# A change to a kernel

A Trainium2 kernel in Tile. Each change is traced through the code before it is run; then its result is given, and at the end why.

## The inputs

From the reference program:

~~~python
kernel_name = 'mk_decoder_preln_d1_seqx_r2_2b562a'
~~~

The reference program's inputs, by name, type and shape:

~~~text
x: float32 [2, 2048, 512]
ctx_1024: float32 [2, 128, 512]
mask_SxS2_bk0: bool [2048, 128]
L0_attn_w_fc: float32 [512, 512]
L0_attn_w_proj: float32 [512, 512]
L0_attn_ln_g: float32 [512]
L0_attn_ln_b: float32 [512]
L0_xattn_Wq: float32 [512, 1024]
L0_xattn_Wk: float32 [512, 1024]
L0_xattn_Wv: float32 [512, 1024]
L0_xattn_Wo: float32 [1024, 512]
L0_ffn_gate_w: float32 [512, 32]
L0_ffn_shared_gate_w: float32 [512, 1024]
L0_ffn_shared_up_w: float32 [512, 1024]
L0_ffn_shared_down_w: float32 [1024, 512]
L0_ffn_routed_gate_w: float32 [32, 512, 1024]
L0_ffn_routed_up_w: float32 [32, 512, 1024]
L0_ffn_routed_down_w: float32 [32, 1024, 512]
~~~

## The kernel

This version passes the check below. Parts that the changes do not touch are left out, as marked.

~~~python
import concourse.bass as bass
import concourse.tile as tile
from concourse import mybir
from contextlib import ExitStack, contextmanager
from itertools import chain, cycle
from concourse.bass import ds
F32 = mybir.dt.float32
FR = mybir.dt.float32r
BF = mybir.dt.bfloat16
I32 = mybir.dt.int32
U32 = mybir.dt.uint32
U8 = mybir.dt.uint8
A = mybir.AluOpType
AF = mybir.ActivationFunctionType
AX = mybir.AxisListType
EN = mybir.EngineType
PSUM = bass.MemoryType.PSUM
DRAM = bass.MemoryType.DRAM
T = 4096
C = 512
E = 32
FI = 1024
EPS = 1e-5
FLT_MAX = 3.4028234663852886e38
CAP = [448, 384] + [256] * 5 + [192] * 4 + [128] * 13 + [64] * 8
BLOCKS = [-(-c // 128) for c in CAP]
BASE = [sum(BLOCKS[:r]) for r in range(E)]
NB = sum(BLOCKS)
NOV = 64
NBLK = NB + NOV
PAIRS = 3
def f32(ap):
    return ap.bitcast(F32)
class Ctx:
    SLOTS = {"A": 8, "B": 8, "C": 6, "D": 6, "E": 4, "F": 8, "G": 4, "H": 3, "I": 2, "J": 2, "K": 2}
    def __init__(self, tc, stack):
        self.tc, self.nc = tc, tc.nc
        enter = stack.enter_context
        self.c = enter(tc.tile_pool(name="c", bufs=1))
        self.sm = enter(tc.tile_pool(name="sm", bufs=3))
        self.raw = enter(tc.tile_pool(name="raw", bufs=6))
        self.W = enter(tc.tile_pool(name="W", bufs=45))
        self.a = enter(tc.tile_pool(name="a", bufs=1))
        self.ps = enter(tc.tile_pool(name="ps", bufs=2, space=PSUM))
    def tile(self, tag, name, dt=F32, shape=(128, 512)):
        return self.a.tile(list(shape), dt, name=name, tag=tag, bufs=self.SLOTS[tag])
    def piece(self, name, shape=(128, 512)):
        return self.W.tile(list(shape), FR, name=name, tag="W")
    def bank(self, tag, name, shape=(128, 512)):
        return self.ps.tile(list(shape), F32, name=name, tag=tag)
    def small(self, name, n=1, dt=F32, bufs=3):
        return self.sm.tile([128, n], dt, name=name, tag=name, bufs=bufs)
    def after(self, *instructions):
        stack = ExitStack()
        for i in instructions:
            stack.enter_context(self.tc.issue_after(i.ins))
        return stack
@contextmanager
def later(g, n):
    g.tc.cur_priority += n
    yield
    g.tc.cur_priority -= n
def split(g, hi, lo, src, lo_engine=None, hi_engine=None):
    if isinstance(lo_engine, cycle):
        lo_engine = next(lo_engine)
    if hi_engine is None:
        g.nc.scalar.copy(hi, src)
    else:
        hi_engine.tensor_copy(hi, src)
    (lo_engine or g.nc.vector).tensor_tensor(lo, src, f32(hi), A.subtract)
def split_steps(g, dram, hi, lo, lo_engine=None):
    for k in range(len(hi)):
        at = 0
        for h, l in zip(hi[k], lo[k]):
            n = h.shape[-1]
            raw = g.raw.tile([128, n], F32, name="raw", tag="raw")
            g.nc.sync.dma_start(raw[:], dram[k * 128:(k + 1) * 128, at:at + n])
            split(g, h, l, raw[:], lo_engine)
            at += n
        if at > 256 or k % 2:
            yield
def weight_steps(g, dram, nk, width, name, lo_engine=None):
    hi, lo = ([[g.piece(name + z)[:] for _ in range(width // 512)] for _ in range(nk)] for z in "hl")
    yield from split_steps(g, dram, hi, lo, lo_engine)
    return hi, lo
def part(w, k, c):
    return w[k][c // 4][:, c % 4 * 128:c % 4 * 128 + 128]
def run(steps):
    try:
        while True:
            next(steps)
    except StopIteration as end:
        return end.value
def rstd(g, var, n, name):
    nc = g.nc
    ve, r0, t, r = (g.small(name + z, n) for z in ("v", "p", "t", "r"))
    nc.vector.tensor_scalar(ve[:], var, EPS, None, A.add)
    g.pow = nc.gpsimd.tensor_tensor(r0[:], ve[:], g.mhalf[:, 0:n], A.pow)
    nc.vector.scalar_tensor_tensor(t[:], r0[:], -0.5, ve[:], A.mult, A.mult)
    nc.vector.tensor_tensor(t[:], t[:], r0[:], A.mult)
    nc.vector.scalar_tensor_tensor(r[:], t[:], 1.5, r0[:], A.add, A.mult)
    return r
def ln_stats(g, xs, name):
    nc = g.nc
    n = len(xs)
    mv = g.sm.tile([128, n, 2], F32, name=name + "m", tag=name + "m")
    for i, x in enumerate(xs):
        s6 = g.small(name + "s", 6)
        nc.vector.bn_stats(s6[:], x)
        nc.vector.bn_aggr(mv[:, i, :], s6[:])
        yield
    return mv, rstd(g, mv[:, :, 1], n, name)
def normalise(g, out, x, mv, rs, i):
    return g.nc.vector.tensor_scalar(out, x, mv[:, i, 0:1], rs[:, i:i + 1], A.subtract, A.mult)
def three(terms):
    (wh, wl), (xh, xl) = terms
    return (wl, xh), (wh, xl), (wh, xh)
def context_steps(g, ctxT, wk, wv, wq, wo, kst, vst):
    nc = g.nc
    pool = nc.gpsimd
# ... lines 121 to 162 left out
def stage0(g, x, wfcT, wpT, lnT, x1, background):
    nc = g.nc
    NT = T // 512
    LAG = 7
    gb = g.c.tile([128, 2, 4], F32, name="gb")
# ... lines 168 to 170 left out
    def prep(t):
        rows = [slice(t * 512 + s * 128, t * 512 + s * 128 + 128) for s in range(4)]
        xt = [g.tile("G", "xt") for _ in rows]
# ... lines 174 to 176 left out
        mv = g.sm.tile([128, 4, 2], F32, name="am", tag="am")
# ... lines 178 to 182 left out
        ve, r0, tt, rs, of = (g.small("a" + z, 8) for z in "vptro")
# ... lines 184 to 195 left out
        for i, v in enumerate(xt):
            y = g.tile("C", "y")
# ... lines 198 to 212 left out
    def prep_head(t, h):
        pt = g.bank("P4", "pt")
        for s in range(4):
            nc.tensor.transpose(pt[:, s * 128:(s + 1) * 128], ys[t][s][:, h * 128:(h + 1) * 128], g.ident)
        g.q = nc.scalar.activation(pt[:], pt[:], AF.Identity, bias=gb[:, 1, h:h + 1], scale=gb[:, 0, h:h + 1])
        qh, ql = g.tile("E", "qh", FR), g.tile("F", "ql", FR)
        split(g, qh[:], ql[:], pt[:])
        qs[t, h] = (qh, ql)
    run(prep(0))
    steps = weight_steps(g, wfcT, 4, 512, "kw", cycle((nc.vector, nc.gpsimd)))
# ... lines 223 to 230 left out
    def av(t, h, kt):
# ... lines 232 to 240 left out
        oT[h] = g.tile("D", "oT")
# ... lines 242 to 244 left out
        for s in range(4):
            rows = x1[t * 512 + s * 128:t * 512 + s * 128 + 128, :]
            b = g.tile("IJ"[s % 2] if t < NT - 1 else "G", "b")
# ... lines 248 to 253 left out
    steps = [(t, h, kt) for t in range(NT) for h in range(4) for kt in range(16)]
    marks = []
    for i, (t, h, kt) in enumerate(steps):
# ... lines 257 to 273 left out
        if i >= LAG:
            av(*steps[i - LAG])
        r = g.tile("K", "rl")
        m0 = nc.scalar.activation(r[:], s[:], AF.Relu)
        apart = i % 8 in (1, 3, 5, 6, 7)
        p = g.tile("H", "p") if apart else s
        m1 = nc.vector.tensor_tensor(p[:], s[:], r[:], A.mult)
        marks = [m0, m1]
        if (t, h, kt) == (NT - 1, 2, 0):
            g.marks = marks
        ph, pl = g.tile("A", "ph", FR), g.tile("B", "pl", FR)
        split(g, ph[:], pl[:], p[:], nc.gpsimd if apart else None, nc.vector if i % 8 == 2 else None)
        P[t, h, kt] = (ph, pl)
    run(background)
    for st in steps[len(steps) - LAG:]:
        av(*st)
def place(t):
    at = t // 4 * 4 + t % 2 * 2 + t % 4 // 2
    return slice(at * 256, at * 256 + 256)
def stage1(g, x1, mask, kst, vst, gate, x2, zT, zF, xs, ef, background):
    nc = g.nc
    NT = T // 256
    yT, Q, PP, PT, V, Z = {}, {}, {}, {}, {}, {}
    def transposed(rows, name, tags="BBEF", banks=("P4", "P4")):
        hi, lo = [], []
        for c in range(2):
            pt = g.bank(banks[c], "tr", (128, 2, 256))
            for k in range(2):
                for s in range(2):
                    nc.tensor.transpose(pt[:, k, s * 128:(s + 1) * 128], rows[s][:, (2 * c + k) * 128:(2 * c + k + 1) * 128], g.ident)
            hi.append(g.tile(tags[c], name + "h", FR, (128, 2, 256)))
            lo.append(g.tile(tags[2 + c], name + "l", FR, (128, 2, 256)))
            split(g, hi[c][:], lo[c][:], pt[:])
        return hi, lo
    def prep(t):
        xt = []
        for s in range(2):
            v = g.raw.tile([128, 512], F32, name="xt", tag="raw")
            nc.sync.dma_start(v[:], x1[t * 256 + s * 128:t * 256 + s * 128 + 128, :])
            xt.append(v)
        mk = g.a.tile([128, 2, 128], U8, name="mk", tag="mk", bufs=2)
# ... lines 315 to 320 left out
        m = g.a.tile([128, 2, 128], F32, name="m", tag="m", bufs=2)
# ... lines 322 to 329 left out
    gw = g.tile("C", "gw", FR, (128, 4, 2 * E))
    graw = g.raw.tile([128, 4, E], F32, name="graw", tag="raw")
    nc.sync.dma_start(graw[:], gate)
    split(g, gw[:, :, 0:E], gw[:, :, E:2 * E], graw[:])
    def load_k(b, q4):
        for p in (2 * q4, 2 * q4 + 1):
            nc.sync.dma_start(f32(kt[p][:]), kst[b, :, p, :, :])
    def load_v(b, q4):
        nc.sync.dma_start(f32(vt[q4][:]), vst[b, :, 2 * q4:2 * q4 + 2, :, :])
# ... lines 339 to 341 left out
    def queries(t, q4):
        hi, lo, m = yT[t]
# ... lines 344 to 351 left out
        qh, ql = g.tile("J", "qh", FR, (128, 2, 256)), g.tile("K", "ql", FR, (128, 2, 256))
        split(g, qh[:], ql[:], o[:])
        Q[t, q4] = (qh, ql)
    def scores(t, q4):
# ... lines 356 to 358 left out
        for s in range(2):
# ... lines 360 to 364 left out
            e = g.tile("A", "e")
# ... lines 366 to 380 left out
    def turn(t, q4):
        e = PP.pop((t, q4))
        PT[t, q4] = []
        for i in range(2):
            pt = g.bank("P4", "pt", (128, 2, 256))
            for h in range(2):
                for s in range(2):
                    hs = slice((2 * i + h) * 128, (2 * i + h + 1) * 128)
                    nc.tensor.transpose(pt[:, h, s * 128:(s + 1) * 128], e[s][:, hs], g.ident)
            p2 = g.tile("HB"[i], "ph", FR, (128, 2, 256)), g.tile("IA"[i], "pl", FR, (128, 2, 256))
            split(g, p2[0][:], p2[1][:], pt[:])
            PT[t, q4].append(p2)
    def values(t, q4, h):
        p2 = PT[t, q4]
        if h == 0:
            V[t, q4] = g.raw.tile([128, 2, 256], F32, name="v", tag="raw")
        v = V[t, q4]
        av = g.bank("P2", "av", (128, 2, 256))
        for i in range(2):
            for n, x_ in enumerate(p2[i][::-1]):
                nc.tensor.matmul(av[:, i, :], vt[q4][:, i, h, :], x_[:, h, :], start=n == 0, stop=n == 1)
        at, other = slice(64 * h, 64 * h + 64), slice(64 - 64 * h, 128 - 64 * h)
        nc.scalar.copy(v[at], av[other])
        nc.vector.tensor_tensor(v[at], av[at], v[at], A.add)
        if h == 0:
            return
        del PT[t, q4]
        vh, vl = g.tile("C", "vh", FR, (128, 2, 256)), g.tile("D", "vl", FR, (128, 2, 256))
        split(g, vh[:], vl[:], v[:], nc.gpsimd)
        V[t, q4] = (vh, vl)
    def outputs(t, q4):
        if q4 == 0:
            Z[t] = [g.bank("P1", "wo") for _ in range(2)]
        v2 = V.pop((t, q4))
        for s in range(2):
            for i in range(2):
                p = 2 * q4 + i
                for n, (w, y) in enumerate(three((wo2, v2))):
                    nc.tensor.matmul(Z[t][s][:], y[:, i, s * 128:(s + 1) * 128], w[p][0], start=p == 0 and n == 0, stop=p == 7 and n == 2)
    def finish(t):
        z = []
        rows = [slice(t * 256 + s * 128, t * 256 + s * 128 + 128) for s in range(2)]
        for s in range(2):
            v = g.tile("G", "xr")
            nc.sync.dma_start(v[:], x1[rows[s], :])
            z.append(v)
        yield
        for s, o in enumerate(Z.pop(t)):
            nc.vector.tensor_tensor(z[s][:], o[:], z[s][:], A.add)
            nc.sync.dma_start(x2[rows[s], :], z[s][:])
        yield
        mv, rs = run(ln_stats(g, [v[:] for v in z], "b"))
        for i, v in enumerate(z):
            normalise(g, v[:], v[:], mv, rs, i)
        yield
        z2 = transposed(z, "z", "BBEF" if t < NT - 2 else "JJKK")
        for i in range(2):
            for c in range(2):
                nc.sync.dma_start(zT[i, :, 2 * c:2 * c + 2, place(t)], f32(z2[i][c][:]))
        with later(g, 40):
            for c in range(2):
                v = g.tile("F", "zf", F32, (128, 2, 256))
                nc.gpsimd.tensor_tensor(v[:], f32(z2[0][c][:]), f32(z2[1][c][:]), A.add)
                nc.sync.dma_start(zF[:, 2 * c:2 * c + 2, place(t)], v[:])
        yield
        lt = g.bank("P4", "lt", (2 * E, 256))
# ... lines 447 to 451 left out
        ls = g.a.tile([2 * E, 256], F32, name="ls", tag="ls", bufs=1)
# ... lines 453 to 457 left out
        l = g.sm.tile([128, 2, E], F32, name="l", tag="l", bufs=2)
        nc.vector.tensor_copy(l[:], lg[:, :, E:2 * E])
        nc.vector.tensor_tensor(l[:], lg[:, :, 0:E], l[:], A.add)
        m8 = g.sm.tile([128, 2, 8], F32, name="m8", tag="m8")
        i8 = g.sm.tile([128, 2, 8], U32, name="i8", tag="i8")
        for s in range(2):
            nc.vector.max(m8[:, s, :], l[:, s, :])
            nc.vector.max_index(i8[:, s, :], m8[:, s, :], l[:, s, :])
        nc.vector.tensor_copy(ef[:, 2 * t:2 * t + 2], i8[:, :, 0])
        sg = g.small("sg", 2)
        nc.scalar.activation(sg[:], m8[:, :, 0], AF.Exp, scale=-1.0)
        nc.vector.tensor_scalar(sg[:], sg[:], 1.0, None, A.add)
        nc.vector.reciprocal(sg[:], sg[:])
        for s in range(2):
            nc.scalar.activation(z[s][:], z[s][:], AF.Copy, scale=sg[:, s:s + 1])
            nc.sync.dma_start(xs[rows[s], :], z[s][:])
    steps = [(t, q4) for t in range(NT) for q4 in range(4)]
    pre, post = {}, {}
    def at(i):
        return steps[i] if 0 <= i < len(steps) else None
    def go(d, k, make):
        if 0 <= k < NT:
            if k not in d:
                d[k] = make(k)
            next(d[k], None)
    for _ in range(2):
        go(pre, 1, prep)
    queries(0, 0)
    for i in range(4 * NT + 12):
        if at(i):
            scores(*at(i))
            if at(i)[0] == NT // 2 - 1:
                load_k(1, i % 4)
        if at(i - 2):
            turn(*at(i - 2))
        if at(i - 3):
            values(*at(i - 3), 0)
        if at(i + 1):
            queries(*at(i + 1))
        if at(i - 5):
            outputs(*at(i - 5))
        if at(i - 3):
            values(*at(i - 3), 1)
            if at(i - 3)[0] == NT // 2 - 1:
                load_v(1, at(i - 3)[1])
        if i % 4 != 1:
            go(pre, (i + 2) // 4 + 1, prep)
        for after in (7, 8, 8, 9, 10, 11):
            if i >= after and (i - after) % 4 == 0:
                go(post, (i - after) // 4, finish)
        for _ in range({4 * NT - 2: 5, 4 * NT - 1: 3, 4 * NT: 2}.get(i, i > 4 * NT)):
            next(background, None)
    run(background)
def bc(ap, axis, n):
    k = ap.shape[-1]
    return ap.unsqueeze(axis).to_broadcast([128, n, k] if axis == 1 else [128, k, n])
def route(g, ef, tab, tri, ids, plan, idx):
    nc = g.nc
    V = nc.vector
    room = []
    def small(name, dt=F32, n=E):
        if not room or room[-1][1] + n > 512:
            room.append([g.W.tile([128, 512], F32, name="small", tag="W"), 0])
        v, at = room[-1]
        room[-1][1] += n
        return v[:, at:at + n].bitcast(dt)
    def big(name, tag="K"):
        return g.tile(tag, "R_" + name, BF, (128, E, E))
    def table(name, a, b, op, c=None, op2=None, tag="K"):
        w = big(name, tag)
        V.tensor_tensor(w[:], a, b, op)
        if c is not None:
            V.tensor_tensor(w[:], w[:], c, op2)
        return w
    def total(out, w):
        V.tensor_reduce(out, w, AX.X, A.add)
    consts = g.a.tile([128, 256], F32, name="consts", tag="m", bufs=2)
# ... lines 535 to 537 left out
    tri32 = g.tile("K", "tri32", F32, (128, 256))
    nc.sync.dma_start(tri32[:], tri)
    trib = g.tile("K", "trib", BF, (128, 256))
# ... lines 541 to 543 left out
    pos, cnt = ([g.W.tile([128, 16, E], F32, name=n, tag="W") for _ in range(2)] for n in ("pos", "cnt"))
# ... lines 545 to 595 left out
    for hf in range(2):
# ... lines 597 to 599 left out
        sel = g.tile("K", "sel", F32, (128, 16, E))
        past = g.tile("K", "past", F32, (128, 16, E))
# ... lines 602 to 614 left out
    pi, hi = small("pi", I32), small("hi", I32)
# ... lines 616 to 633 left out
PRODUCTS = {1: (0, "A11", "B11"), 2: (0, "A12", "B21"), 3: (2, "S4", "B22"), 4: (1, "A22", "T4"),
            5: (2, "S1", "T1"), 6: (1, "S2", "T2"), 7: (1, "S3", "T3")}
TURN = (1, 6, 5, 7, 2, 4, 3)
INPUTS = {"A11": "EEEE", "S2": "FFFF", "S1": "FFFF", "S3": "AAAA", "A12": "AAAA", "A22": "BBBB", "S4": "BBBB"}
def sums(g, zF, G, out):
    nc = g.nc
    for n in "1234":
        out["S" + n] = []
    for j in range(2):
        a = {}
        for half in range(2):
            for c in range(2):
                a[half, c] = v = g.W.tile([128, 512], F32, name="zs", tag="W")
                at = G * 1024 + half * 512
                nc.sync.dma_start(v[:], zF[:, 2 * c + j, at:at + 512])
        yield
        s3, s1, s2, s4 = a[1, 0], a[1, 1], a[0, 0], a[0, 1]
        nc.gpsimd.tensor_tensor(s1[:], s1[:], s3[:], A.add)
        nc.gpsimd.tensor_tensor(s3[:], s2[:], s3[:], A.subtract)
        yield
        nc.gpsimd.tensor_tensor(s2[:], s1[:], s2[:], A.subtract)
        nc.gpsimd.tensor_tensor(s4[:], s4[:], s2[:], A.subtract)
        for n, v in zip("1234", (s1, s2, s3, s4)):
            out["S" + n].append(v)
        yield
def shared_weights(g, sgu, p, w, engines):
    nc = g.nc
    engines = cycle(engines)
    def load(src):
        v = g.raw.tile([128, 512], F32, name="raw", tag="raw")
        nc.sync.dma_start(v[:], src)
        return v
    def put(name, v):
        w[name] = g.piece("swh"), g.piece("swl")
        split(g, w[name][0][:], w[name][1][:], v[:], next(engines))
    def minus(out, x, y):
        nc.gpsimd.tensor_tensor(out[:], x[:], y[:], A.subtract)
    b11 = load(sgu[p, 0])
    put("B11", b11)
    yield
    b12, b22 = load(sgu[p, 1]), load(sgu[p, 3])
    minus(b11, b12, b11)
    t2 = g.raw.tile([128, 512], F32, name="raw", tag="raw")
    minus(t2, b22, b11)
    put("T2", t2)
    yield
    put("T1", b11)
    yield
    minus(b12, b22, b12)
    put("T3", b12)
    yield
    b21 = load(sgu[p, 2])
    put("B21", b21)
    yield
    minus(b21, b21, t2)
    put("T4", b21)
    yield
    put("B22", b22)
    yield
def down_weights(g, wd, p, w):
    for c in range(2):
        raw = g.raw.tile([128, 512], F32, name="raw", tag="raw")
        g.nc.sync.dma_start(raw[:], wd[(2 * p + c) * 128:(2 * p + c + 1) * 128, :])
        w[c] = g.piece("dwh"), g.piece("dwl")
        split(g, w[c][0][:], w[c][1][:], raw[:], (g.nc.gpsimd, g.nc.vector)[c])
        yield
def load_z(g, zT, Z, SUM, G, name):
    tags = iter(INPUTS[name])
    Z[name] = o = []
    for j in range(2):
        o.append([g.tile(next(tags), "z", FR) for _ in range(2)])
        if name[0] == "S":
            split(g, o[j][0][:], o[j][1][:], SUM[name][j][:], g.nc.gpsimd)
            continue
        at = G * 1024 + (int(name[1]) - 1) * 512
        for i in range(2):
            g.nc.sync.dma_start(f32(o[j][i][:]), zT[i, :, (int(name[2]) - 1) * 2 + j, at:at + 512])
def shared_start(g, zT, zF, sgu, first):
    w, Z, SUM = first
    weights, parts = shared_weights(g, sgu, 0, w, (g.nc.gpsimd,)), sums(g, zF, 0, SUM)
    def several(steps, n):
        for _ in range(n):
            next(steps)
            yield
    yield from several(weights, 1)
    load_z(g, zT, Z, SUM, 0, "A11")
    yield from several(parts, 3)
    yield from several(weights, 1)
    yield from several(parts, 3)
    load_z(g, zT, Z, SUM, 0, "S2")
    yield from several(weights, 1)
    load_z(g, zT, Z, SUM, 0, "S1")
    yield
    for n in ("S3", "A12", "A22", "S4"):
        yield from several(weights, 1)
        load_z(g, zT, Z, SUM, 0, n)
def shared(g, zT, zF, x2, out, first, sgu, wd, routing, rest, rest_weights):
    nc = g.nc
    NG = T // 1024
    w, Z, SUM = first
    H, ACC = {}, {}
    def rows(G, half, s):
        at = (4 * G + s // 2 * 2 + half) * 256 + s % 2 * 128
        return slice(at, at + 128)
    def up(G, p, w, between):
        banks = [[g.bank(tag, "gu") for _ in range(2)] for tag in ("P1", "P2", "P3")]
        begun = set()
        P1, U2, U3 = ([None, None] for _ in range(3))
        new = []
        def gate_or_up(x, v, s, half, c):
            if x == 0:
                nc.scalar.activation(s[:], v, AF.Silu)
                return
            nc.vector.tensor_tensor(s[:], v, s[:], A.mult)
            hh, hl = g.tile("C", "hh", FR), g.tile("D", "hl", FR)
            split(g, hh[:], hl[:], s[:])
            H[G, p, half, c] = hh, hl
        for n in TURN:
            at, a, b = PRODUCTS[n]
            for x in range(2):
                o = banks[at][x]
                for j in range(2):
                    wj = [v[:, x * 256 + j * 128:x * 256 + j * 128 + 128] for v in w[b]]
                    for m, (y, z) in enumerate(three((wj, [v[:] for v in Z[a][j]]))):
                        nc.tensor.matmul(o[:], y, z, start=(at, x) not in begun, stop=j == 1 and m == 2, skip_group_check=True)
                        begun.add((at, x))
                if n == 1:
                    P1[x] = g.tile("G", "p1")
                    nc.scalar.copy(P1[x][:], o[:])
                elif n == 6:
                    U2[x] = g.tile("H", "u2")
                    nc.vector.tensor_tensor(U2[x][:], o[:], P1[x][:], A.add)
                elif n == 7:
                    U3[x] = g.tile("I", "u3")
                    nc.vector.tensor_tensor(U3[x][:], o[:], P1[x][:], A.add)
                    nc.vector.tensor_tensor(U3[x][:], banks[2][x][:], U3[x][:], A.add)
                    if x == 0:
                        gate_or_up(0, U3[0][:], U3[0], 1, 1)
                    else:
                        gate_or_up(1, U3[1][:], U3[0], 1, 1)
                elif n == 2:
                    if x == 0:
                        new.append(g.tile("H", "s"))
                    gate_or_up(x, o[:], new[0], 0, 0)
                elif n == 4:
                    nc.vector.tensor_tensor(P1[x][:], o[:], P1[x][:], A.add)
                    gate_or_up(x, P1[x][:], P1[0], 1, 0)
                elif n == 3:
                    nc.vector.tensor_tensor(U2[x][:], o[:], U2[x][:], A.add)
                    gate_or_up(x, U2[x][:], U2[0], 0, 1)
            between(a)
    def down(G, p, w, half, s):
        o = g.bank("P4", "d")
        for c in range(2):
            for n, (v, y) in enumerate(three(([z[:] for z in w[c]], H[G, p, half, c]))):
                nc.tensor.matmul(o[:], y[:, s * 128:(s + 1) * 128], v, start=c == 0 and n == 0, stop=c == 1 and n == 2)
        r = rows(G, half, s)
        if p == 0:
            ACC[half, s] = g.W.tile([128, 512], F32, name="acc", tag="W")
            nc.sync.dma_start(ACC[half, s][:], x2[r, :])
        b = ACC[half, s]
        nc.vector.tensor_tensor(b[:], o[:], b[:], A.add)
        if p == PAIRS - 1:
            nc.sync.dma_start(out[r, :], b[:])
    steps = [(G, p) for G in range(NG) for p in range(PAIRS)]
    before, parts = [], None
    for n, (G, p) in enumerate(steps):
        last = n + 1 == len(steps)
        if p == PAIRS - 2 and G + 1 < NG:
            parts = sums(g, zF, G + 1, SUM)
        wn = {}
        ahead = chain(down_weights(g, wd, p, w), rest_weights if last else shared_weights(g, sgu, steps[n + 1][1], wn, (nc.vector, nc.gpsimd)))
        def between(a):
            for _ in range(2):
                next(ahead, None)
            if parts:
                next(parts, None)
            if p == PAIRS - 1 and G + 1 < NG:
                load_z(g, zT, Z, SUM, G + 1, a)
            if before:
                down(*before.pop(0))
            if n > 0:
                next(routing, None)
        up(G, p, w, between)
        while before:
            down(*before.pop(0))
        for _ in ahead:
            pass
        before = [(G, p, w, half, s) for half in (1, 0) for s in range(4)]
        w = wn
    run(routing)
    rest.load(0)
    while before:
        down(*before.pop(0))
def rest_weights(g, wg, wu, wd):
    g.rest = {}
    for name, w in (("g", wg), ("u", wu)):
        g.rest[name] = o = [[], []]
        for z in range(2):
            t = [g.piece("rw", (128, 2, 256)) for _ in range(2)]
            o[z] += [[t[k // 2][:, k % 2, :]] for k in range(4)]
        yield from split_steps(g, w[:, 256 * PAIRS:], *o)
    g.rest["d"] = yield from weight_steps(g, wd[256 * PAIRS:, :], 2, 512, "rd")
class Rest:
    def __init__(self, g, zT, out):
        self.g, self.zT, self.out = g, zT, out
        self.Z, self.S, self.H = {}, {}, {}
    def load(self, b):
        g, nc = self.g, self.g.nc
        z = []
        for c in range(2):
            z.append([])
            for i in range(2):
                v = g.tile("E", "z", FR, (128, 2, 256))
                nc.sync.dma_start(f32(v[:]), self.zT[i, :, 2 * c:2 * c + 2, place(b)])
                z[c].append(v)
        self.Z[b] = z
    def product(self, b, which, tag):
        g, nc = self.g, self.g.nc
        p = g.bank(tag, which, (128, 2, 256))
        for i in range(2):
            n = 0
            for k in range(4):
                for w, x in three((g.rest[which], self.Z[b][k // 2])):
                    nc.tensor.matmul(p[:, i, :], part(w, k, i), x[:, k % 2, :], start=n == 0, stop=n == 11)
                    n += 1
        return p
    def gate(self, b):
        g, nc = self.g, self.g.nc
        p = self.product(b, "g", "P2")
        s = g.tile("G", "s", F32, (128, 2, 256))
        nc.scalar.activation(s[:], p[:], AF.Silu)
        self.S[b] = s
    def up(self, b):
        g, nc = self.g, self.g.nc
        p = self.product(b, "u", "P3")
        s = self.S.pop(b)
        nc.vector.tensor_tensor(s[:], p[:], s[:], A.mult)
        hh, hl = g.tile("C", "hh", FR, (128, 2, 256)), g.tile("D", "hl", FR, (128, 2, 256))
        split(g, hh[:], hl[:], s[:])
        self.H[b] = hh, hl
        del self.Z[b]
    def down(self, b):
        g, nc = self.g, self.g.nc
        h = self.H.pop(b)
        for j in range(2):
            o = g.bank("P1", "d")
            n = 0
            for k in range(2):
                for w, y in three((g.rest["d"], h)):
                    nc.tensor.matmul(o[:], y[:, k, j * 128:(j + 1) * 128], w[k][0], start=n == 0, stop=n == 5)
                    n += 1
            v = g.tile("I", "v")
            nc.scalar.copy(v[:], o[:])
            nc.gpsimd.dma_start(self.out[b * 256 + j * 128:b * 256 + j * 128 + 128, :], v[:], accum_op=A.add)
def routed(g, xs, rest, plan, idx, wg, wu, wd, out):
# ... lines 890 to 892 left out
    half = [r for r in range(E) if CAP[r] == 64]
# ... lines 894 to 897 left out
        big, one, half = big[1:], [r for r in one if r not in few], half[1:]
    X, S, HT, W = {}, {}, {}, {}
    turns = {"u": cycle("W"), "d": cycle("A" * 8 + "B" * 8), "raw": cycle("rFrFFrFrFFrFrF")}
    def raw_tile():
        tag = next(turns["raw"])
        return g.raw.tile([128, 512], F32, name="raw", tag="raw") if tag == "r" else g.tile(tag, "raw")
    def piece(name, which):
        tag = next(turns["d" if which == "d" else "u"])
        return g.piece(name)[:] if tag == "W" else g.tile(tag, name, FR)[:]
    def load(r, which):
        if r not in W:
            W[r] = {"e": nc.values_load(plan[0:1, r:r + 1], engines=[EN.SP], min_val=0, max_val=E - 1)}
        src, width = {"g": (wg, 1024), "u": (wu, 1024), "d": (wd, 512)}[which]
        m = src[ds(W[r]["e"], 1), :, :].rearrange("o k d -> (o k) d")
        hi, lo = [None] * 8, [None] * 8
        for n in range(8):
            k = n if width == 512 else 2 * n % 8 + n // 4
            hi[k], lo[k] = piece("rh", which), piece("rl", which)
            raw = raw_tile()
            rows, cols = (k, 0) if width == 512 else (k // 2, k % 2)
            nc.sync.dma_start(raw[:], m[rows * 128:(rows + 1) * 128, cols * 512:(cols + 1) * 512])
            split(g, hi[k], lo[k], raw[:])
        W[r][which] = hi, lo
    def gather(b, r, m):
        X[b] = []
        for j in range(-(-m // 128)):
            x = g.tile("H", "x")
            rows = slice(0, min(m, 128))
            nc.gpsimd.indirect_dma_start(out=x[rows], out_offset=None, in_=xs,
                                         in_offset=bass.IndirectOffsetOnAxis(ap=idx[rows, b + j:b + j + 1], axis=0))
            X[b].append(x)
    def turned(x, m, bank, tags):
        for k in range(4):
            nc.tensor.transpose(bank[:, k * m:(k + 1) * m], x[0:m, k * 128:(k + 1) * 128], g.ident[0:m, 0:m])
        hi = g.tile(tags[0], "th", FR, (128, 4, 128))
        if m == 64:
            split(g, hi[:, :, 0:64], hi[:, :, 64:128], bank[:, 0:256].rearrange("p (k n) -> p k n", k=4))
            return (hi,)
        lo = g.tile(tags[1], "tl", FR, (128, 4, 128))
        split(g, hi[:], lo[:], bank[:].rearrange("p (k n) -> p k n", k=4))
        return hi, lo
    def turn(b, r, m, tag="P1"):
# ... lines 940 to 944 left out
        for c in range(2):
# ... lines 946 to 949 left out
            hi, lo = g.tile("J", "th", FR, (128, 2, 256)), g.tile("K", "tl", FR, (128, 2, 256))
            split(g, hi[:], lo[:], pt[:])
            X[b].append((hi, lo))
    def product(p, x, w):
        n, last = 0, len(x) * (1 + len(x[0][0])) - 1
        for (xk, k), wk in zip(x, w):
            terms = three((wk, xk)) if len(xk) == 2 else [(v, xk[0]) for v in wk[::-1]]
            for v, y in terms:
                nc.tensor.matmul(p[:], y[:, k, :], v, start=n == 0, stop=n == last)
                n += 1
    def up_product(b, r, which, tag):
        hi, lo = W[r][which]
        for n in range(2):
            p = g.bank(tag, which)
            product(p, [(X[b], k) for k in range(4)], [(hi[2 * k + n], lo[2 * k + n]) for k in range(4)])
            yield p
    def both(out, p, n=0):
        at, other = slice(64 * n, 64 * n + 64), slice(64 - 64 * n, 128 - 64 * n)
        nc.scalar.copy(out[at], p[other])
        nc.vector.tensor_tensor(out[at], p[at], out[at], A.add)
    def gate(b, r, m):
        S[b] = []
        for n, p in enumerate(up_product(b, r, "g", "P2")):
            if m == 64:
                if n == 0:
                    S[b].append(g.tile("G", "s"))
                both(S[b][0], p, n)
            else:
                s = g.tile("G", "s")
# ... lines 979 to 982 left out
    def up(b, r, m):
        if m == 64:
            u = g.tile("D", "u")
            for n, p in enumerate(up_product(b, r, "u", "P3")):
                both(u, p, n)
            s = S[b][0]
            nc.vector.tensor_tensor(s[:], u[:], s[:], A.mult)
            return
        for s, p in zip(S[b], up_product(b, r, "u", "P3")):
            nc.vector.tensor_tensor(s[:], p[:], s[:], A.mult)
    def hidden(b, r, part):
        if part == 0:
            HT[b] = []
        for q in (2 * part, 2 * part + 1):
# ... lines 997 to 1008 left out
            s = g.tile("G", "s", F32, (128, 2, 256))
            nc.scalar.activation(s[:], o[0][:], AF.Silu)
            nc.vector.tensor_tensor(s[:], o[1][:], s[:], A.mult)
            hh, hl = g.tile("C", "hh", FR, (128, 2, 256)), g.tile("D", "hl", FR, (128, 2, 256))
            split(g, hh[:], hl[:], s[:])
            HT[b].append((hh, hl))
    def turn_h(b, r, m):
        if m == 64:
# ... lines 1017 to 1021 left out
            for n in range(2):
                h = g.tile("C", "th", FR, (128, 4, 128))
# ... lines 1024 to 1027 left out
    def down(b, r, m):
        h = HT.pop(b)
        hi, lo = W[r]["d"]
        for j in range(-(-m // 128)):
            o = g.bank("P1", "d")
            if m < 256:
                product(o, [(h[k // 4], k % 4) for k in range(8)], list(zip(hi, lo)))
            else:
                n = 0
                for k in range(8):
                    for w, y in three(((hi[k], lo[k]), h[k // 2])):
                        nc.tensor.matmul(o[:], y[:, k % 2, j * 128:(j + 1) * 128], w, start=n == 0, stop=n == 23)
                        n += 1
            v = g.tile("I", "v")
            if m == 64:
                both(v, o)
            else:
                nc.scalar.copy(v[:], o[:])
            rows = slice(0, min(m, 128))
            nc.gpsimd.indirect_dma_start(out=out, out_offset=bass.IndirectOffsetOnAxis(ap=idx[rows, b + j:b + j + 1], axis=0),
                                         in_=v[rows], in_offset=None, bounds_check=T - 1, oob_is_err=False, compute_op=A.add)
# ... lines 1049 to 1051 left out
        at = 0
# ... lines 1053 to 1060 left out
    def prepare(b, r, m):
        if r is None:
            if b > 0:
                rest.load(b)
        else:
            gather(b, r, m)
    def first(b, r, m):
        if r is None:
            rest.gate(b)
        elif m < 256:
            gate(b, r, m)
        else:
            hidden(b, r, 0)
    def second(b, r, m):
        if r is None:
            rest.up(b)
        elif m < 256:
            up(b, r, m)
        else:
            hidden(b, r, 1)
    def third(b, r, m):
        if r is None:
            rest.down(b)
        else:
            down(b, r, m)
    def turn_x(b, r, m, *tag):
        if r is not None:
            turn(b, r, m, *tag)
    def turn_hidden(b, r, m):
        if r is not None:
            turn_h(b, r, m)
# ... lines 1092 to 1099 left out
        last = r is not None and (i + 1 == len(blocks) or blocks[i + 1][1] != r)
        if i + 2 < len(blocks):
            prepare(*blocks[i + 2])
        if last and r in nxt:
# ... lines 1104 to 1109 left out
        if last and r in nxt:
# ... lines 1111 to 1119 left out
def overflow(g, xs, plan, ids, wg, wu, wd, out):
    nc, tc = g.nc, g.tc
    with tc.tile_pool(name="a4", bufs=1) as a, tc.tile_pool(name="ps4", bufs=1, space=PSUM) as ps:
        n = nc.values_load(plan[0:1, 96:97], min_val=0, max_val=NOV)
        with tc.For_i(0, n, 1) as i:
            e = nc.values_load(plan[0:1, ds(i + 32, 1)], engines=[EN.SP], min_val=0, max_val=E - 1)
            ix = a.tile([128, 1], I32, name="ix")
            nc.sync.dma_start(ix[:], ids[:, ds(i + NB, 1)])
            w = []
            for src, nk, width in ((wg, 4, 1024), (wu, 4, 1024), (wd, 8, 512)):
                v = a.tile([128, nk, width], F32, name=f"w{len(w)}")
                nc.sync.dma_start(v[:], src[ds(e, 1), :, :].rearrange("o (k p) d -> p (o k) d", p=128))
                w.append(v)
            x = a.tile([128, C], F32, name="x")
            nc.gpsimd.indirect_dma_start(out=x[:], out_offset=None, in_=xs,
                                         in_offset=bass.IndirectOffsetOnAxis(ap=ix[:, 0:1], axis=0))
            pt = ps.tile([128, 512], F32, name="pt")
            for k in range(4):
                nc.tensor.transpose(pt[:, k * 128:(k + 1) * 128], x[:, k * 128:(k + 1) * 128], g.ident)
            xT = a.tile([128, 512], F32, name="xT")
            nc.vector.tensor_copy(xT[:], pt[:])
            h = a.tile([128, 2, 512], F32, name="h")
            for c in range(2):
                o = []
                for j in range(2):
                    p = ps.tile([128, 512], F32, name=f"p{j}{c}")
# ... lines 1146 to 1150 left out
            ht = a.tile([128, 2, 512], F32, name="ht")
            for c in range(2):
                p = ps.tile([128, 512], F32, name=f"q{c}")
# ... lines 1154 to 1156 left out
            p = ps.tile([128, 512], F32, name="dn")
            for k in range(8):
                nc.tensor.matmul(p[:], ht[:, k // 4, (k % 4) * 128:(k % 4 + 1) * 128], w[2][:, k, :], start=k == 0, stop=k == 7)
            v = a.tile([128, 512], F32, name="v")
# ... lines 1161 to 1163 left out
def constants():
    import numpy as np
    tab = np.zeros((128, 160), np.float32)
    tab[:, 0:64] = np.arange(64)
    tab[:, 64:96] = BASE
    tab[:, 96:128] = CAP
    tab[:, 128:160] = np.arange(32)[None, :] * 128 + np.arange(128)[:, None]
    tri = np.ones((128, 256), np.float32)
    tri[:, 0:128] = np.triu(np.ones((128, 128), np.float32), 1)
    return {"tab": tab, "tri": tri, "ident": np.eye(128, dtype=np.float32)}
def build(tc, I, out):
    from contextlib import ExitStack
    nc = tc.nc
    with ExitStack() as outer:
        const = outer.enter_context(tc.tile_pool(name="k", bufs=1))
        d = outer.enter_context(tc.tile_pool(name="dr", bufs=1, space=DRAM))
        ident = const.tile([128, 128], F32, name="ident")
        plan = const.tile([128, 97], I32, name="plan")
        kst = d.tile([2, 128, 8, 2, 256], F32, name="kst")
        vst = d.tile([2, 128, 8, 2, 128], F32, name="vst")
        x1 = d.tile([T, C], F32, name="x1")
        x2 = d.tile([T, C], F32, name="x2")
        zT = d.tile([2, 128, 4, T], F32, name="zT")
        zF = d.tile([128, 4, T], F32, name="zF")
        xs = d.tile([T + 1, C], F32, name="xs")
        ids = d.tile([128, NBLK], I32, name="ids")
        with ExitStack() as inner:
            g = Ctx(tc, inner)
            g.ident = ident[:]
            g.mhalf = g.c.tile([128, 8], F32, name="mhalf")
            nc.gpsimd.memset(g.mhalf[:], -0.5)
            ef = g.c.tile([128, E], F32, name="ef")
            idx = g.c.tile([128, NB], I32, name="idx")
            with later(g, 20):
                nc.sync.dma_start(ident[:], I["ident"])
                empty = g.tile("A", "empty", I32, (128, NBLK))
                nc.gpsimd.memset(empty[:], T)
                nc.sync.dma_start(ids[:], empty[:])
            stage0(g, I["x"], I["wfcT"], I["wpT"], I["lnT"], x1,
                   context_steps(g, I["ctxT"], I["wk"], I["wv"], I["wq"], I["wo"], kst, vst))
            zero = g.c.tile([128, 4], F32, name="zero")
            nc.gpsimd.memset(zero[:], 0.0)
            nc.sync.dma_start(xs[T:T + 1, :].rearrange("o (p k) -> (o p) k", p=128), zero[:])
            first = [{}, {}, {}]
            stage1(g, x1, I["mask"], kst, vst, I["gate"], x2, zT, zF, xs, ef, shared_start(g, zT, zF, I["sgu"], first))
            rest = Rest(g, zT, out)
            shared(g, zT, zF, x2, out, first, I["sgu"], I["sd"],
                   route(g, ef, I["tab"], I["tri"], ids, plan, idx), rest, rest_weights(g, I["sg"], I["su"], I["sd"]))
            routed(g, xs[:], rest, plan, idx, I["rg"], I["ru"], I["rd"], out)
        g.tc = tc
        overflow(g, xs[:], plan, ids, I["rg"], I["ru"], I["rd"], out)
def kernel(x, ctx_1024, mask_SxS2_bk0, L0_attn_w_fc, L0_attn_w_proj, L0_attn_ln_g, L0_attn_ln_b, L0_xattn_Wq, L0_xattn_Wk,
           L0_xattn_Wv, L0_xattn_Wo, L0_ffn_gate_w, L0_ffn_shared_gate_w, L0_ffn_shared_up_w, L0_ffn_shared_down_w,
           L0_ffn_routed_gate_w, L0_ffn_routed_up_w, L0_ffn_routed_down_w):
    import numpy as np
    import concourse.bacc as bacc
    from concourse.bass_utils import run_bass_kernel_spmd
    def arr(a):
        return np.ascontiguousarray(a)
    gu = np.stack([np.asarray(w)[:, :256 * PAIRS].reshape(2, 2, 128, PAIRS, 2, 128)
                   for w in (L0_ffn_shared_gate_w, L0_ffn_shared_up_w)])
    arrays = {
        "x": arr(np.asarray(x).reshape(T, C)),
        "ctxT": arr(np.asarray(ctx_1024).reshape(256, C).T),
        "mask": arr(np.asarray(mask_SxS2_bk0).view(np.uint8).reshape(16, 128, 128).transpose(1, 0, 2)).reshape(128, 2048).view(np.int32),
        "wfcT": arr(np.asarray(L0_attn_w_fc).T),
        "wpT": arr(np.asarray(L0_attn_w_proj).T),
# ... lines 1231 to 1239 left out
    I = {k: nc.dram_tensor(f"in_{k}", a.shape, mybir.dt.from_np(a.dtype), kind="ExternalInput").ap() for k, a in arrays.items()}
    out = nc.dram_tensor("out_0_dram", (T, C), F32, kind="ExternalOutput").ap()
# ... lines 1242 to 1246 left out
~~~

## The check

Each version is built for the chip and then run in the instruction-level simulator with its race detector on. The run must end, and the outputs must be finite and agree with the reference within bounds. A version can fail by a data race, a semaphore race, a deadlock, NaN or inf, wrong values, a read of memory that it has not written, or a refusal by the build. The simulator fills memory that was never written with NaN and refuses most reads of bytes that still belong to an earlier tile. Tile gives a tile its slot at its first write; tiles of one tag take their slots in the order in which the code first writes them, while other ready work may be reordered; a deadlock over slots is found when the kernel is built. The race detector takes semaphore waits and drains, with what follows from them, as order. Queue order serves between TensorE's matmuls and transposes, except in the row-tile case below; on another engine it does not order a compute instruction's write after an earlier compute instruction's read, whatever the distance. It also counts as data races, when nothing orders them, two engines on one PSUM bank and 32-partition quadrant, reads included; two matmuls from different row tiles of one tiling mode into one bank and quadrant; and two Pool instructions in which different Q7 cores both read or both write the same 16 partitions, the cores being counted from each operand's start partition. A wait on an engine's compute instruction covers its earlier compute instructions. Most reads of SBUF or PSUM bytes last written under another tensor's name are refused, padding included.

## Change 1, to the kernel above

~~~diff
--- before.py
+++ after.py
@@ -290,7 +290,7 @@
 def place(t):
     at = t // 4 * 4 + t % 2 * 2 + t % 4 // 2
     return slice(at * 256, at * 256 + 256)
-def stage1(g, x1, mask, kst, vst, gate, x2, zT, zF, xs, ef, background):
+def stage1(g, x1, mask, kst, vst, gate, x2, zT, zF, xs, ef, start):
     nc = g.nc
     NT = T // 256
     yT, Q, PP, PT, V, Z = {}, {}, {}, {}, {}, {}
@@ -439,7 +439,7 @@
                 nc.sync.dma_start(zT[i, :, 2 * c:2 * c + 2, place(t)], f32(z2[i][c][:]))
         with later(g, 40):
             for c in range(2):
-                v = g.tile("F", "zf", F32, (128, 2, 256))
+                v = g.tile("F", "zf", F32, (128, 2, 256)) if t < NT - 2 else g.W.tile([128, 2, 256], F32, name="zf", tag="W")
                 nc.gpsimd.tensor_tensor(v[:], f32(z2[0][c][:]), f32(z2[1][c][:]), A.add)
                 nc.sync.dma_start(zF[:, 2 * c:2 * c + 2, place(t)], v[:])
         yield
@@ -472,6 +472,7 @@
             nc.scalar.activation(z[s][:], z[s][:], AF.Copy, scale=sg[:, s:s + 1])
             nc.sync.dma_start(xs[rows[s], :], z[s][:])
     steps = [(t, q4) for t in range(NT) for q4 in range(4)]
+    loads = start.load()
     pre, post = {}, {}
     def at(i):
         return steps[i] if 0 <= i < len(steps) else None
@@ -505,9 +506,11 @@
         for after in (7, 8, 8, 9, 10, 11):
             if i >= after and (i - after) % 4 == 0:
                 go(post, (i - after) // 4, finish)
-        for _ in range({4 * NT - 2: 5, 4 * NT - 1: 3, 4 * NT: 2}.get(i, i > 4 * NT)):
-            next(background, None)
-    run(background)
+        if i >= 32 and i % 2 == 0:
+            start.make()
+        if i >= 4 * NT - 2:
+            next(loads, None)
+    run(loads)
 def bc(ap, axis, n):
     k = ap.shape[-1]
     return ap.unsqueeze(axis).to_broadcast([128, n, k] if axis == 1 else [128, k, n])
@@ -656,16 +659,15 @@
         for n, v in zip("1234", (s1, s2, s3, s4)):
             out["S" + n].append(v)
         yield
-def shared_weights(g, sgu, p, w, engines):
+def shared_weights(g, sgu, p, w):
     nc = g.nc
-    engines = cycle(engines)
     def load(src):
         v = g.raw.tile([128, 512], F32, name="raw", tag="raw")
         nc.sync.dma_start(v[:], src)
         return v
     def put(name, v):
         w[name] = g.piece("swh"), g.piece("swl")
-        split(g, w[name][0][:], w[name][1][:], v[:], next(engines))
+        split(g, w[name][0][:], w[name][1][:], v[:], nc.gpsimd)
     def minus(out, x, y):
         nc.gpsimd.tensor_tensor(out[:], x[:], y[:], A.subtract)
     b11 = load(sgu[p, 0])
@@ -695,43 +697,70 @@
         raw = g.raw.tile([128, 512], F32, name="raw", tag="raw")
         g.nc.sync.dma_start(raw[:], wd[(2 * p + c) * 128:(2 * p + c + 1) * 128, :])
         w[c] = g.piece("dwh"), g.piece("dwl")
-        split(g, w[c][0][:], w[c][1][:], raw[:], (g.nc.gpsimd, g.nc.vector)[c])
-        yield
-def load_z(g, zT, Z, SUM, G, name):
+        split(g, w[c][0][:], w[c][1][:], raw[:])
+        yield
+class Start:
+    WEIGHTS = {"B11": "+0", "T1": "+1-0", "T2": "+3-1+0", "T3": "+3-1", "B21": "+2", "T4": "+2-3+1-0", "B22": "+3"}
+    SUMS = {"S1": "+2+3", "S2": "+2+3-0", "S3": "+0-2", "S4": "+1-2-3+0"}
+    def __init__(self, g, zT, zF, wS, zS, sgu):
+        self.g, self.zT, self.wS, self.zS = g, zT, wS, zS
+        self.w, self.Z = {}, {}
+        self.jobs = [(wS[n], v, [sgu[0, k] for k in range(4)]) for n, v in enumerate(self.WEIGHTS.values())]
+        for j in range(2):
+            src = [zF[:, c + j, half:half + 512] for half in (0, 512) for c in (0, 2)]
+            self.jobs += [(zS[n, j], v, src) for n, v in enumerate(self.SUMS.values())]
+    def make(self):
+        g, nc = self.g, self.g.nc
+        if not self.jobs:
+            return
+        out, signs, src = self.jobs.pop(0)
+        total = None
+        for sign, k in zip(signs[::2], signs[1::2]):
+            v = g.tile("D", "part")
+            nc.sync.dma_start(v[:], src[int(k)])
+            if total is None:
+                total = v
+            else:
+                nc.gpsimd.tensor_tensor(total[:], total[:], v[:], A.add if sign == "+" else A.subtract)
+        hi = g.tile("C", "hi", FR)
+        split(g, hi[:], total[:], total[:], nc.gpsimd)
+        nc.sync.dma_start(out[0], f32(hi[:]))
+        nc.sync.dma_start(out[1], total[:])
+    def load(self):
+        g = self.g
+        for n in TURN:
+            a, b = PRODUCTS[n][1:]
+            at = list(self.WEIGHTS).index(b)
+            self.w[b] = g.piece("swh"), g.piece("swl")
+            for i in range(2):
+                g.nc.sync.dma_start(f32(self.w[b][i][:]), self.wS[at, i])
+            if a[0] == "S":
+                z = z_tiles(g, a)
+                for j in range(2):
+                    for i in range(2):
+                        g.nc.sync.dma_start(f32(z[j][i][:]), self.zS[int(a[1]) - 1, j, i])
+                self.Z[a] = z
+            else:
+                self.Z[a] = load_z(g, self.zT, None, 0, a)
+            yield
+def z_tiles(g, name):
     tags = iter(INPUTS[name])
-    Z[name] = o = []
+    return [[g.tile(next(tags), "z", FR) for _ in range(2)] for _ in range(2)]
+def load_z(g, zT, SUM, G, name):
+    z = z_tiles(g, name)
     for j in range(2):
-        o.append([g.tile(next(tags), "z", FR) for _ in range(2)])
         if name[0] == "S":
-            split(g, o[j][0][:], o[j][1][:], SUM[name][j][:], g.nc.gpsimd)
+            split(g, z[j][0][:], z[j][1][:], SUM[name][j][:], g.nc.gpsimd)
             continue
         at = G * 1024 + (int(name[1]) - 1) * 512
         for i in range(2):
-            g.nc.sync.dma_start(f32(o[j][i][:]), zT[i, :, (int(name[2]) - 1) * 2 + j, at:at + 512])
-def shared_start(g, zT, zF, sgu, first):
-    w, Z, SUM = first
-    weights, parts = shared_weights(g, sgu, 0, w, (g.nc.gpsimd,)), sums(g, zF, 0, SUM)
-    def several(steps, n):
-        for _ in range(n):
-            next(steps)
-            yield
-    yield from several(weights, 1)
-    load_z(g, zT, Z, SUM, 0, "A11")
-    yield from several(parts, 3)
-    yield from several(weights, 1)
-    yield from several(parts, 3)
-    load_z(g, zT, Z, SUM, 0, "S2")
-    yield from several(weights, 1)
-    load_z(g, zT, Z, SUM, 0, "S1")
-    yield
-    for n in ("S3", "A12", "A22", "S4"):
-        yield from several(weights, 1)
-        load_z(g, zT, Z, SUM, 0, n)
-def shared(g, zT, zF, x2, out, first, sgu, wd, routing, rest, rest_weights):
+            g.nc.sync.dma_start(f32(z[j][i][:]), zT[i, :, (int(name[2]) - 1) * 2 + j, at:at + 512])
+    return z
+def shared(g, zT, zF, x2, out, start, sgu, wd, routing, rest, rest_weights):
     nc = g.nc
     NG = T // 1024
-    w, Z, SUM = first
-    H, ACC = {}, {}
+    w, Z = start.w, start.Z
+    H, ACC, SUM = {}, {}, {}
     def rows(G, half, s):
         at = (4 * G + s // 2 * 2 + half) * 256 + s % 2 * 128
         return slice(at, at + 128)
@@ -744,9 +773,9 @@
             if x == 0:
                 nc.scalar.activation(s[:], v, AF.Silu)
                 return
-            nc.vector.tensor_tensor(s[:], v, s[:], A.mult)
+            nc.vector.tensor_tensor(v, v, s[:], A.mult)
             hh, hl = g.tile("C", "hh", FR), g.tile("D", "hl", FR)
-            split(g, hh[:], hl[:], s[:])
+            split(g, hh[:], hl[:], v)
             H[G, p, half, c] = hh, hl
         for n in TURN:
             at, a, b = PRODUCTS[n]
@@ -776,11 +805,11 @@
                         new.append(g.tile("H", "s"))
                     gate_or_up(x, o[:], new[0], 0, 0)
                 elif n == 4:
-                    nc.vector.tensor_tensor(P1[x][:], o[:], P1[x][:], A.add)
-                    gate_or_up(x, P1[x][:], P1[0], 1, 0)
+                    nc.vector.tensor_tensor(o[:], o[:], P1[x][:], A.add)
+                    gate_or_up(x, o[:], P1[0], 1, 0)
                 elif n == 3:
-                    nc.vector.tensor_tensor(U2[x][:], o[:], U2[x][:], A.add)
-                    gate_or_up(x, U2[x][:], U2[0], 0, 1)
+                    nc.vector.tensor_tensor(o[:], o[:], U2[x][:], A.add)
+                    gate_or_up(x, o[:], U2[0], 0, 1)
             between(a)
     def down(G, p, w, half, s):
         o = g.bank("P4", "d")
@@ -802,14 +831,14 @@
         if p == PAIRS - 2 and G + 1 < NG:
             parts = sums(g, zF, G + 1, SUM)
         wn = {}
-        ahead = chain(down_weights(g, wd, p, w), rest_weights if last else shared_weights(g, sgu, steps[n + 1][1], wn, (nc.vector, nc.gpsimd)))
+        ahead = chain(down_weights(g, wd, p, w), rest_weights if last else shared_weights(g, sgu, steps[n + 1][1], wn))
         def between(a):
             for _ in range(2):
                 next(ahead, None)
             if parts:
                 next(parts, None)
             if p == PAIRS - 1 and G + 1 < NG:
-                load_z(g, zT, Z, SUM, G + 1, a)
+                Z[a] = load_z(g, zT, SUM, G + 1, a)
             if before:
                 down(*before.pop(0))
             if n > 0:
@@ -1185,6 +1214,8 @@
         x2 = d.tile([T, C], F32, name="x2")
         zT = d.tile([2, 128, 4, T], F32, name="zT")
         zF = d.tile([128, 4, T], F32, name="zF")
+        wS = d.tile([7, 2, 128, 512], F32, name="wS")
+        zS = d.tile([4, 2, 2, 128, 512], F32, name="zS")
         xs = d.tile([T + 1, C], F32, name="xs")
         ids = d.tile([128, NBLK], I32, name="ids")
         with ExitStack() as inner:
@@ -1204,10 +1235,10 @@
             zero = g.c.tile([128, 4], F32, name="zero")
             nc.gpsimd.memset(zero[:], 0.0)
             nc.sync.dma_start(xs[T:T + 1, :].rearrange("o (p k) -> (o p) k", p=128), zero[:])
-            first = [{}, {}, {}]
-            stage1(g, x1, I["mask"], kst, vst, I["gate"], x2, zT, zF, xs, ef, shared_start(g, zT, zF, I["sgu"], first))
+            start = Start(g, zT, zF, wS, zS, I["sgu"])
+            stage1(g, x1, I["mask"], kst, vst, I["gate"], x2, zT, zF, xs, ef, start)
             rest = Rest(g, zT, out)
-            shared(g, zT, zF, x2, out, first, I["sgu"], I["sd"],
+            shared(g, zT, zF, x2, out, start, I["sgu"], I["sd"],
                    route(g, ef, I["tab"], I["tri"], ids, plan, idx), rest, rest_weights(g, I["sg"], I["su"], I["sd"]))
             routed(g, xs[:], rest, plan, idx, I["rg"], I["ru"], I["rd"], out)
         g.tc = tc
~~~

### Trace

1. The hunks in order.
   - `stage1`: parameter `background` becomes `start`.
   - `finish`: `zf` uses tag F for `t < NT - 2` and a W slot for t = 14 and 15.
   - `stage1` loop: `loads = start.load()`, `start.make()` on even i from 32, `next(loads, None)` from i = 62, then `run(loads)`.
   - `shared_weights`: all lo parts go on Pool. `down_weights`: lo on Vector.
   - `Start`: jobs through tags D and C into DRAM `wS` and `zS`; `load` fills W pieces and z tiles of tags A, B, E, F.
   - `z_tiles` and `load_z` now return the list; `shared_start` is gone; `shared` takes `start`.
   - `gate_or_up` and products 4 and 3: results are built in place in `v` or `o` (PSUM P1, P2, P3).
   - `between`: `Z[a] = load_z(...)`. `build`: `wS`, `zS`, `start`.

2. Are the seven weight formulas those of the removed block? The old chain, still in `shared_weights`, gives T1 = B12 - B11, T2 = B22 - T1 = B22 - B12 + B11, T3 = B22 - B12 and T4 = B21 - T2 = B21 - B22 + B12 - B11. The strings with indices 0..3 for B11, B12, B21, B22 are "+1-0", "+3-1+0", "+3-1" and "+2-3+1-0", the same. Each begins with "+", so `total = v` for the first term loses no sign. The index is right on both sides: `enumerate(self.WEIGHTS.values())` writes and `list(self.WEIGHTS).index(b)` reads.

3. And the sums? `src` runs half outside and c inside: 0 = (0, c=0), 1 = (0, c=1), 2 = (1, c=0), 3 = (1, c=1), with channel `c + j` for c in (0, 2), the old `2 * c + j`. In `sums`, s1 = src3 + src2, s3 = src0 - src2, s2 = s1 - src0, s4 = src1 - s2. The strings "+2+3", "+2+3-0", "+0-2" and "+1-2-3+0" agree. `zS[n, j]` is written and `zS[int(a[1]) - 1, j, i]` read, so S1..S4 map to 0..3.

4. Do all jobs finish being written before they are read, and is `zF` there? There are 7 + 2·4 = 15 jobs, at i = 32, 34, ..., 60. The first sum job is the eighth, at i = 46. The sum jobs together need `zF` columns 0..1023, which are `place(t)` for t = 0..3 (`at` = 0, 2, 1, 3). `finish(3)` reaches its fourth segment at i = 9 + 12 = 21. The first `load` is at i = 62, after job 15 at 60. Every `wS` and `zS` half is written by `out[0]` and `out[1]`. These are DRAM tiles of a Tile pool, so their reads are tracked against the writes; the removed direct handover through SBUF needs no wait of its own.

5. Is `split(g, hi[:], total[:], total[:], nc.gpsimd)` sound, with source and lo the same tile? ScalarE copies `total` to `hi`; then Pool computes total - f32(hi) into `total`, elementwise at the same address. It depends on `hi`, and the write after ScalarE's read is a tracked hazard on the same tile. All operands are SBUF, so Pool is allowed, and all start at partition 0, so each Q7 core keeps its own 16 partitions. One difference: the lo half is now plain F32 rather than FR and arrives unrounded in an FR tile by DMA through `f32(...)`. Any rounding in the matmul is relative to lo, itself a small remainder of hi, so no visible error follows.

6. Can tag D or C run out? D has 6 slots. At `make` in iteration i, `outputs(i-5)` has already run, so the printed `vl` users are those of i-3 and i-4: two. A job keeps `total` and, in code order, needs one more part at a time because each earlier part is released after its add. Four slots suffice on the printed lines. For C: `gw` 1, `vh` 2, `hi` 1, of 6. The left-out lines of `scores`, `queries` and `prep` may use these tags; that is not seen.

7. Does F deadlock? `load` takes S2 ("FFFF") at i = 63 and S1 at i = 64, filling all 8 slots until `shared`. `finish(14)` makes `zf` at i = 9 + 56 = 65 and `finish(15)` at 69. In F these would wait for ever on tiles released only later, but both meet `t < NT - 2` false and go to W. Their `transposed` tags are "JJKK", so no lo part takes F either. `finish(13)`, at 61, uses F for lo and `zf`; its printed readers come before the loads of 63 in code order. `prep(15)` ends by i = 57 and its tiles serve `queries` up to i = 62.

8. And E, A, B? A11 takes 4 E at i = 62; in that iteration `queries(15, 3)` and the post steps come first in the code. The old generator also loaded A11 at i = 62. S3 and A12 take A at i = 65 and 66: `turn` of step 63 is at 65, and at 66 `values(...)` of that step comes before the load, so 4 + 1, then 8, fit. A22 and S4 take B at 67 and 68, after `values` of step 63; `finish` 14 and 15 do not use B.

9. Does W hold? The 14 pieces of `load` replace the same 14 plus up to 8 `zs` tiles held before. The 4 `zf` tiles are transient, read only by a DMA, and two are live per finish. The late priority of `zf` can delay later W first writes, but their inputs are earlier J/K tiles, so no cycle arises.

10. `gate_or_up(x, v, ...)` now writes `v`. Is a PSUM `v` destroyed before its last use? Bank pair 0 takes products 1, 2; pair 1 takes 6, 7, 4; pair 2 takes 5, 3, by TURN. The in-place writes come at n = 2, 4 and 3, the last matmul of each pair. `banks[2][x]` is read at n = 7, before 3. No matmul accumulates onto Vector-written data: the next step gets new `banks` and `start` from an empty `begun`. At n = 7 x = 1, `v` is `U3[1]` in SBUF, used nowhere later.

11. Are the operands legal? `tensor_tensor(o, o, P1)` and `tensor_tensor(v, v, s)` have one PSUM input each and F32 output; the Trainium skill's PSUM page allows VectorE one PSUM tensor input and 4-byte writes. `split` from PSUM has ScalarE read `v` and Vector read `v` with SBUF `hh`. Two engines on one bank at once would be a collision, but Vector's subtract needs `hh` from ScalarE's copy, and Tile serialises same-bank pairs of a tensor. At n = 4 x = 0, `P1[0]` is overwritten by Silu after the add read it, and x = 1 uses `P1[1]` for the add; the dataflow matches the old one.

12. Do names and returns connect? `Start.load` sets `self.w[b]` and `self.Z[a]` for all seven; `shared` takes `start.w`, `start.Z` and its own `SUM`, filled by `sums` for G + 1 before `load_z` at p = 2 reads it: `parts` starts at p = 1 and has six steps over seven `between` calls. `shared_weights` has only four-argument calls left. `run(loads)` on an exhausted generator returns at once.

13. No fault was met. The riskiest new access is the load of all eight F tiles at i = 63 and 64 ahead of two more `finish` calls; `if t < NT - 2 else g.W.tile(...)` closes it. What remains open is unseen use of D and C in stage 1. The forecast is that the version passes.

Verdict before the run: it passes the check (chance of passing: 84 in 100).

### Result

The version passed the check.

## Why change 1 passed

A near version deadlocked:

~~~text
DeadlockException: Deadlock detected!
Tile z_20172 (needed by I-20176, InstDMACopy from kernel.py::757) is waiting for a slot of tag 'E' of pool 'a' (bufs=4); all of that tag's slots are held by z_19103, z_19104, z_19105, z_19106.
Tile zf_19399 (needed by I-19400, InstTensorTensor from kernel.py::443) is waiting for a slot of tag 'F' of pool 'a' (bufs=8); all of that tag's slots are held by z_19235, z_19236, z_19237, z_19238, z_19318, z_19319, z_19320, z_19321.
Tile z_20414 (needed by I-20418, InstDMACopy from kernel.py::757) is waiting for a slot of tag 'B' of pool 'a' (bufs=8); all of that tag's slots are held by z_19512, z_19513, z_19514, z_19515, z_19558, z_19559, z_19560, z_19561.
[cut]
~~~

From that version to this one:

~~~diff
--- before.py
+++ after.py
@@ -440,5 +440,5 @@
         with later(g, 40):
             for c in range(2):
-                v = g.tile("F", "zf", F32, (128, 2, 256))
+                v = g.tile("F", "zf", F32, (128, 2, 256)) if t < NT - 2 else g.W.tile([128, 2, 256], F32, name="zf", tag="W")
                 nc.gpsimd.tensor_tensor(v[:], f32(z2[0][c][:]), f32(z2[1][c][:]), A.add)
                 nc.sync.dma_start(zF[:, 2 * c:2 * c + 2, place(t)], v[:])
~~~

The change could most easily break where `load` takes the eight F slots early. `INPUTS` gives S2 and S1 "FFFF" each. Their turns come at i = 63 and 64, and `shared` reads them through its last G = 0 step. The fourth segment of `finish(14)` comes only at i = 65, that of `finish(15)` at 69. With `v = g.tile("F", "zf", ...)` for every t, as in the near version, `zf` asks for a ninth F tile.

The message shows this: `zf_19399`, needed by an InstTensorTensor, waits for tag F, whose eight slots are held by `z_19235` to `z_19238` and `z_19318` to `z_19321`, likely S2 and S1. The rest of the cycle is not printed. Likely the waiting add keeps `finish(14)`'s J and K tiles, so `finish(15)` cannot split its transposes; it holds P4 banks that `down` needs, and S2 and S1 are never finished with. The E and B waits are likely later loads behind it.

The line `if t < NT - 2 else g.W.tile(...)` takes t = 14 and 15 out of F. The rule, from the check and the message: a tile takes its slot at its first write, and a tag has only its `bufs` slots. The near version was refused while building, so nothing reached a chip.

The trace in hindsight. The forecast was right. Step 7 decided it: it set S2 and S1 at i = 63 and 64 against `finish` at 65 and 69, and said that in F these "would wait for ever". The message bears this out. Recounted: fifteen jobs at i = 32 to 60, the eighth at 46, `finish(3)` at 21, six `sums` steps over seven `between` calls, all as traced. Step 6's count for D and C, and the slot counts of step 8, rested partly on left-out lines; the build's success shows that these tags do not deadlock in this version, not that each count is exact. Step 9's claim of no cycle from W is settled likewise. Step 5's argument on the unrounded lo half was unmeasured; the pass shows only that it stays within the bounds.

To carry over. When a prefetch into a tag is moved ahead of remaining loop trips, list every later first write of that tag in those trips, and check that each finds a slot whose release does not wait on the prefetch's own consumers, or that those consumers do not in turn wait, directly or through other held tiles and banks, on that write.
